# A change to a kernel

A Trainium2 kernel in Tile for eight cores. Each change is traced through the code before it is run; then its result is given, and at the end why.

## The inputs

From the reference program:

~~~python
kernel_name = 'mk_prb_d1_jaxref_r4_728603'
~~~

The reference program's inputs, by name, type and shape, before any split over the cores:

~~~text
L0_attn_x: bfloat16 [16, 1024, 256]
L0_attn_log_A: bfloat16 [256, 32]
L0_attn_B_w: bfloat16 [32, 256]
L0_attn_B_b: bfloat16 [32]
L0_attn_C_w: bfloat16 [32, 256]
L0_attn_C_b: bfloat16 [32]
L0_attn_D_skip: bfloat16 [256]
L0_attn_dt_w: bfloat16 [256, 256]
L0_attn_dt_b: bfloat16 [256]
L0_ffn_wg: bfloat16 [256, 8]
L0_ffn_w1: bfloat16 [8, 256, 1024]
L0_ffn_b1: bfloat16 [8, 1024]
L0_ffn_w2: bfloat16 [8, 1024, 256]
L0_ffn_b2: bfloat16 [8, 256]
~~~

## The kernel

This version passes the check below. Parts that the changes do not touch are left out, as marked.

~~~python
import numpy as np
import concourse.bass as bass
import concourse.tile as tile
from concourse import mybir
from concourse.kernels.custom_comms.mesh import tile_mesh_allgather_device
BF = mybir.dt.bfloat16
F32 = mybir.dt.float32
I32 = mybir.dt.int32
U32 = mybir.dt.uint32
ACTF = mybir.ActivationFunctionType
OP = mybir.AluOpType
AX = mybir.AxisListType
NCORE = 8
S = 1024
D = 256
NST = 32
E = 8
H = 1024
NT = 16
CAP = 4096
NSLOT_T = 39
NG = 4
GN = NST // NG
def input_shard_spec():
    return {"L0_attn_x": (("core_a", "core_b", "hbm"), None, None)}
def kernel(tc: tile.TileContext, ins: dict, outs: list) -> None:
    nc = tc.nc
# ... lines 28 to 34 stand in the diff
    iota8_d = nc.inline_tensor(np.arange(8, dtype=np.float32)[None, :], name="c_iota8")
    iotaj_d = nc.inline_tensor(
        np.repeat(np.arange(40, dtype=np.float32), 8)[None, :], name="c_iotaj"
    )
    before_d = nc.inline_tensor(np.tril(np.ones((8, 8), np.float32), -1), name="c_before")
    from contextlib import ExitStack
    with ExitStack() as stk:
        cst = stk.enter_context(tc.tile_pool(name="cst", bufs=1))
        big = stk.enter_context(tc.tile_pool(name="big", bufs=1))
        tmp = stk.enter_context(tc.tile_pool(name="tmp", bufs=2))
        rep = stk.enter_context(tc.tile_pool(name="rep", bufs=GN + 2))
        lop = stk.enter_context(tc.tile_pool(name="lop", bufs=3))
        ysp = stk.enter_context(tc.tile_pool(name="ysp", bufs=2 * NG + 1))
        ffp = stk.enter_context(tc.tile_pool(name="ffp", bufs=2))
        dr = stk.enter_context(tc.tile_pool(name="dr", bufs=1, space=bass.MemoryType.DRAM))
        psU = stk.enter_context(tc.psum_pool(name="psU", bufs=2))
        psY = stk.enter_context(tc.psum_pool(name="psY", bufs=1))
        psM = stk.enter_context(tc.psum_pool(name="psM", bufs=2))
# ... lines 53 to 67 stand in the diff
        nc.gpsimd.affine_select(
# ... lines 69 to 115 stand in the diff
        bcT = cst.tile([128, 2, 64], BF, name="bcT")
        pt = mtile([128, 2, D], BF)
        for k in range(2):
            for m in range(2):
                nc.tensor.transpose(pt[:, k, m * 128 : (m + 1) * 128], dtw[:, m, k * 128 : (k + 1) * 128], ident[:])
        nc.scalar.copy(wT[:], pt[:])
        pt = mtile([128, 2, 64], BF)
# ... lines 123 to 136 stand in the diff
            for i in range(lo, hi):
                st = tmp.tile([128, nc.vector.BN_STATS_DIM], F32, name="bnst", bufs=8)
                nc.vector.bn_stats(st[:], x_sb[:, i, :])
                sts.append(st)
            for i in range(lo, hi):
                nc.vector.bn_aggr(mv[:, i, :], sts[i - lo][:])
            lv = tmp.tile([128, 8], F32, name="lv")
            nc.scalar.activation(lv[:, 0 : hi - lo], mv[:, lo:hi, 1], ACTF.Ln, bias=eps[:])
            nc.scalar.activation(rstd[:, lo:hi], lv[:, 0 : hi - lo], ACTF.Exp, scale=-0.5)
        def normalise(lo, hi):
            for i in range(lo, hi):
                nc.vector.tensor_scalar(
                    xn[:, i, :], x_sb[:, i, :], mv[:, i, 0:1], rstd[:, i : i + 1], OP.subtract, OP.mult
                )
        def flip(dst, src, lo):
            p = mtile([128, 2, 512], BF)
            for k in range(2):
                for j in range(4):
                    nc.tensor.transpose(
                        p[:, k, j * 128 : (j + 1) * 128], src[:, lo + j, k * 128 : (k + 1) * 128], ident[:]
                    )
            nc.scalar.copy(dst[:, :, lo * 128 : (lo + 4) * 128], p[:])
        dt = big.tile([128, 2, NT * 128], F32, name="dt")
        wTok = big.tile([128, NT, D], BF, name="wTok")
        b_sb = big.tile([128, NT, NST], BF, name="b_sb")
        c_dram = [dr.tile([NST, S], BF, name="c_dram%d" % s) for s in range(2)]
        def proj_b(s, nb):
            pb = mtile([128, 4, NST])
            lo = s * 8 + nb * 4
            for j in range(4):
                for k in range(2):
                    nc.tensor.matmul(
                        pb[:, j, :],
                        lhsT=xnT[:, k, (lo + j) * 128 : (lo + j + 1) * 128],
                        rhs=bcT[:, k, 0:32],
                        start=k == 0,
                        stop=k == 1,
                    )
            nc.vector.tensor_tensor(
# ... lines 176 to 182 stand in the diff
                    nc.tensor.matmul(
                        pc[:],
                        lhsT=bcT[:, k, 32:64],
                        rhs=xnT[:, k, s * 1024 + nb * 512 : s * 1024 + (nb + 1) * 512],
# ... lines 187 to 196 stand in the diff
            for k in range(2):
                nc.tensor.matmul(
                    z[:], lhsT=wT[:, k, hf * 128 : (hf + 1) * 128], rhs=xnT[:, k, cols], start=k == 0, stop=k == 1
                )
            a = tmp.tile([128, 512], F32, name="sp_a")
            r = tmp.tile([128, 512], F32, name="sp_r")
            nc.scalar.activation(a[:], z[:], ACTF.Abs, bias=dtb_f[:, hf : hf + 1])
            if eng is nc.vector:
                nc.vector.tensor_scalar(r[:], z[:], dtb_f[:, hf : hf + 1], 0.0, OP.add, OP.max)
            else:
                nc.scalar.activation(r[:], z[:], ACTF.Relu, bias=dtb_f[:, hf : hf + 1])
            return a, r
        def dt_f(s, hf, nb, eng, a, r):
            cols = slice(s * 1024 + nb * 512, s * 1024 + (nb + 1) * 512)
            nc.scalar.activation(a[:], a[:], ACTF.Exp, scale=-1.0)
            nc.scalar.activation(a[:], a[:], ACTF.Ln, bias=1.0)
            eng.tensor_tensor(dt[:, hf, cols], r[:], a[:], OP.add)
            w = tmp.tile([128, 512], BF, name="w")
            eng.tensor_tensor(w[:], dt[:, hf, cols], xnT[:, hf, cols], OP.mult)
            return w
        def proj_w(s, hf, nb, w):
            p = mtile([128, 4, 128], BF)
            for j in range(4):
                nc.tensor.transpose(p[:, j, :], w[:, j * 128 : (j + 1) * 128], ident[:])
            lo = s * 8 + nb * 4
            nc.scalar.copy(wTok[:, lo : lo + 4, hf * 128 : (hf + 1) * 128], p[:])
        y_parts = {}
        reps = {}
        cost = {"P": 0.0, "D": 0.0}
        def rep_load(s, n):
            nc.sync.dma_start(
                out=reps[s, n][0][:],
                in_=c_dram[s][n : n + 1, :].partition_broadcast(128).rearrange("p o t -> p (o t)"),
            )
        def rep_tiles(s, n, load=True):
            cr = rep.tile([128, 1024], BF, name="cr")
            dg = rep.tile([128, 8, 128], BF, name="dg")
            nc.gpsimd.affine_select(
                out=dg[:],
                in_=b_sb[:, s * 8 : (s + 1) * 8, n : n + 1].to_broadcast([128, 8, 128]),
                pattern=[[0, 8], [1, 128]],
                compare_op=OP.is_equal,
                fill=0.0,
                base=0,
                channel_multiplier=-1,
            )
            cost["P"] += 1.05
            reps[s, n] = cr, dg
            if load:
# ... lines 246 to 253 left out
        for lo, hi in CUTS:
            units += [(1, NG - 1, hf, (NG - 1) * GN + q, lo, hi) for hf in range(2) for q in range(GN)]
            ends.append(len(units) - 1)
        NU = len(units)
        carry = cst.tile([128, 2 * GN], BF, name="carry")
        y_last = {}
        ab, uu, hh, hcs, ys_ps = {}, {}, {}, {}, {}
        def emit_a(i):
            s, g, hf, n, lo, hi = units[i]
            t = lop.tile([128, 1024], F32, name="ab", tag="abar", bufs=4)
            nc.scalar.activation(
                t[:, 0 : hi - lo], dt[:, hf, s * 1024 + lo : s * 1024 + hi], ACTF.Exp, scale=negA[:, hf, n : n + 1]
            )
            ab[i] = t
# ... lines 268 to 278 left out
                )
            uu[i] = u
        def emit_s(i):
            s, g, hf, n, lo, hi = units[i]
            w = hi - lo
            h = lop.tile([128, 1024], BF, name="h", tag="h", bufs=4)
            c = hf * GN + n % GN
            nc.vector.tensor_tensor_scan(
                h[:, 0:w], ab.pop(i)[:, 0:w], uu.pop(i)[:, 0:w],
                0.0 if lo == 0 else carry[:, c : c + 1], OP.mult, OP.add,
            )
            if hi < 1024:
                nc.vector.tensor_copy(carry[:, c : c + 1], h[:, w - 1 : w])
                cost["D"] += 0.06
            hh[i] = h
            cost["D"] += 0.06 + 2.133 * w / 1024
        def emit_h(i, eng):
            s, g, hf, n, lo, hi = units[i]
            w = hi - lo
            hc = lop.tile([128, 1024], BF, name="hc", tag="hc", bufs=4)
            eng.tensor_tensor(hc[:, 0:w], hh.pop(i)[:, 0:w], reps[s, n][0][:, lo:hi], OP.mult)
            hcs[i] = hc
        def emit_n(i):
            s, g, hf, n, lo, hi = units[i]
            q = n - g * GN
            w = hi - lo
            blocks = [(b, min(b + 512, w)) for b in range(0, w, 512)]
            if q == 0:
                ys_ps[0] = [psY.tile([128, 512], F32, name="y%d" % nb) for nb in range(len(blocks))]
            hc = hcs.pop(i)
            for nb, (b0, b1) in enumerate(blocks):
                nc.tensor.matmul(
                    ys_ps[0][nb][:, 0 : b1 - b0], lhsT=ident[:], rhs=hc[:, b0:b1],
                    start=q == 0, stop=q == GN - 1,
                )
            if q == GN - 1:
                ys = ysp.tile([128, 1024], BF, name="ys")
                for nb, (b0, b1) in enumerate(blocks):
                    nc.scalar.copy(ys[:, b0:b1], ys_ps[0][nb][:, 0 : b1 - b0])
                if w == 1024:
                    y_parts[s, hf, g] = ys
                else:
                    for j in range(lo // 128, hi // 128):
                        y_last[hf, j] = ys[:, j * 128 - lo : (j + 1) * 128 - lo]
        gate = cst.tile([128, NT, 2], F32, name="gate")
        slot = cst.tile([128, NT, 2], I32, name="slot")
        te = cst.tile([1, 40], I32, name="te")
        xd = dr.tile([40 * 128, D], BF, name="xd")
        od = dr.tile([40 * 128, D], BF, name="od")
# ... lines 328 to 338 stand in the diff
                in_=zero[:].unsqueeze(1).to_broadcast([128, 10, 1024]),
            )
            R["xT"] = big.tile([128, 2, NT * 128], BF, name="xT", tag="xT")
        def router_1():
            xT = R["xT"]
            pl = mtile([128, NT + 1, E])
            for j in range(NT):
                for k in range(2):
                    nc.tensor.matmul(
                        pl[:, j, :], lhsT=xT[:, k, j * 128 : (j + 1) * 128], rhs=wg[:, k, :], start=k == 0, stop=k == 1
# ... lines 349 to 354 stand in the diff
            t1 = r_tile("t1", sh)
            nc.vector.tensor_tensor(
                t1[:], mv[:, :, 0:1].to_broadcast(sh), cs[:].unsqueeze(1).to_broadcast(sh), OP.mult
            )
            nc.vector.tensor_tensor(lg[:], pl[:, 0:NT, :], t1[:], OP.subtract)
            nc.vector.tensor_tensor(lg[:], lg[:], rstd[:].unsqueeze(2).to_broadcast(sh), OP.mult)
            r_tile("mx", [128, NT, 8])
            r_tile("ix", [128, NT, 8], U32)
            cost["D"] += 0.9
        def router_2(lo):
            for j in range(lo, lo + 8):
                nc.vector.max(R["mx"][:, j, :], R["lg"][:, j, :])
            for j in range(lo, lo + 8):
                nc.vector.max_index(R["ix"][:, j, :], R["mx"][:, j, :], R["lg"][:, j, :])
            cost["D"] += 1.25
        def router_3():
            mx, ix = R["mx"], R["ix"]
            ed = r_tile("ed", [128, NT])
            nc.vector.tensor_tensor(ed[:], mx[:, :, 1], mx[:, :, 0], OP.subtract)
            nc.scalar.activation(ed[:], ed[:], ACTF.Exp)
            ixf = r_tile("ixf", [128, NT, 2])
            nc.vector.tensor_copy(ixf[:], ix[:, :, 0:2])
            mask = r_tile("mask", sh4, BF)
            for k in range(2):
                nc.vector.tensor_tensor(
# ... lines 380 to 388 stand in the diff
            nc.tensor.matmul(pp[:, 0, :, :].rearrange("p i c -> p (i c)"), lhsT=upper[:], rhs=mflat, start=True, stop=True)
            nc.tensor.matmul(pp[:, 1, :, :].rearrange("p i c -> p (i c)"), lhsT=ones[:], rhs=mflat, start=True, stop=True)
            tot = r_tile("tot", [128, NT, 2 * E])
            pre = r_tile("pre", sh4)
            nc.scalar.copy(tot[:], pp[:, 1, :, :])
# ... lines 394 to 400 stand in the diff
                nc.vector.tensor_copy(nx[:, 0:stp, :], cum[:, 0:stp, :])
                nc.vector.tensor_tensor(nx[:, stp:, :], cum[:, stp:, :], cum[:, : NT - stp, :], OP.add)
                cum = nx
            grand = r_tile("grand", [128, 2, E])
            nc.vector.tensor_copy(grand[:], cum[:, NT - 1, :].rearrange("p (k e) -> p k e", k=2))
            pref = pre[:].rearrange("p i k e -> p i (k e)")
            nc.vector.tensor_tensor(pref, pref, cum[:], OP.add)
            nc.vector.tensor_tensor(pref, pref, tot[:], OP.subtract)
            every = r_tile("every", [128, 8, 2 * E])
            tile_mesh_allgather_device(
                tc, every[:], grand[:].rearrange("p k e -> p (k e)"), "R p f -> S p R f", replica_groups=groups
            )
            cost["D"] += 2.3
        def router_5():
            grand, pre, mask = R["grand"], R["pre"], R["mask"]
            ne = r_tile("ne", [128, E])
            nc.vector.tensor_tensor(ne[:], grand[:, 0, :], grand[:, 1, :], OP.add)
            nc.vector.tensor_scalar(ne[:], ne[:], 127.0, None, OP.add)
            nti = r_tile("nti", [128, E], I32)
            nc.vector.tensor_copy(nti[:], ne[:])
            nc.vector.tensor_single_scalar(nti[:], nti[:], 7, OP.arith_shift_right)
            ntf = r_tile("ntf", [128, E])
            nc.vector.tensor_copy(ntf[:], nti[:])
            one8 = r_tile("one8", [128, E])
            nc.vector.memset(one8[:], 1.0)
            inc = r_tile("inc", [128, E])
            nc.vector.tensor_tensor_scan(inc[:], one8[:], ntf[:], 0.0, OP.mult, OP.add)
            off = r_tile("off", [128, 2, E])
            nc.vector.tensor_tensor(off[:, 0, :], inc[:], ntf[:], OP.subtract)
            nc.vector.tensor_scalar(off[:, 0, :], off[:, 0, :], 128.0, None, OP.mult)
            nc.vector.tensor_tensor(off[:, 1, :], off[:, 0, :], grand[:, 0, :], OP.add)
            t2 = tmp.tile(sh4, F32, name="t2", tag="cum0", bufs=1)
            nc.vector.tensor_tensor(t2[:], pre[:], off[:].unsqueeze(1).to_broadcast(sh4), OP.add)
            nc.vector.tensor_tensor(t2[:], t2[:], mask[:], OP.mult)
# ... lines 435 to 442 stand in the diff
            nc.vector.tensor_copy(te[:], tef[:])
            cost["D"] += 3.0
        scattered = []
        def scatter(j):
            for k in range(2):
                w = nc.gpsimd.indirect_dma_start(
                    out=xd[:, :],
                    out_offset=bass.IndirectOffsetOnAxis(ap=slot[:, j, k : k + 1].bitcast(U32), axis=0),
                    in_=xn[:, j, :],
                    in_offset=None,
                )
                tc.declare_no_dep(w.ins, group="scatter", reason="the slots of two scatters differ")
                tc.add_to_no_dep_group("scatter", w.ins)
                scattered.append(w)
# ... lines 457 to 463 stand in the diff
                gp[:].rearrange("p k e -> p (k e)"), tv[:].rearrange("p r c -> p c r"), axis=AX.X, op=OP.add
            )
            all0 = r_tile("all0", [128, E])
            nc.vector.tensor_reduce(all0[:], every[:, :, 0:E].rearrange("p r e -> p e r"), axis=AX.X, op=OP.add)
            nc.vector.tensor_tensor(gp[:, 1, :], gp[:, 1, :], all0[:], OP.add)
            nc.vector.tensor_tensor(pre[:], pre[:], gp[:].unsqueeze(1).to_broadcast(sh4), OP.add)
            nc.vector.tensor_tensor(pre[:], pre[:], mask[:], OP.mult)
            loc = r_tile("loc", [128, NT, 2])
            nc.vector.tensor_reduce(loc[:], pre[:], axis=AX.X, op=OP.add)
            nc.vector.tensor_scalar(loc[:], loc[:], float(CAP), None, OP.is_lt)
            nc.vector.tensor_tensor(gate[:, :, 0], den[:], loc[:, :, 0], OP.mult)
            nc.vector.tensor_tensor(ed[:], ed[:], den[:], OP.mult)
# ... lines 476 to 518 stand in the diff
                start=True, stop=False, skip_group_check=True,
            )
            for c in range(4):
                for k in range(2):
# ... lines 523 to 536 stand in the diff
                nc.tensor.matmul(p[:], lhsT=hT[:, c, :], rhs=w2s[:, c, :], start=False, stop=c == 7)
            o = ffp.tile([128, D], BF, name="o_sb")
            nc.scalar.copy(o[:], p[:])
            nc.sync.dma_start(out=od[j * 128 : (j + 1) * 128, :], in_=o[:])
# ... lines 541 to 566 stand in the diff
                nc.tensor.matmul(
                    p[:, hf * 128 : (hf + 1) * 128], lhsT=xnT[:, hf, i * 128 : (i + 1) * 128], rhs=diagD[:, hf, :],
                    start=False, stop=False, skip_group_check=True,
                )
            for hf in range(2):
                for g in gs:
                    nc.tensor.matmul(
                        p[:, hf * 128 : (hf + 1) * 128],
                        lhsT=y_parts[s, hf, g][:, j * 128 : (j + 1) * 128],
                        rhs=ident[:],
                        start=False, stop=hf == 1 and g == gs[-1], skip_group_check=True,
                    )
            nc.scalar.copy(of[s][:, j, :], p[:])
        def experts(i, more):
            s, j = divmod(i, 8)
            p = mtile([128, D])
# ... lines 583 to 591 stand in the diff
            p = mtile([128, D])
            nc.tensor.matmul(p[:], lhsT=ident[:], rhs=of[1][:, j, :], start=True, stop=False, skip_group_check=True)
            for hf in range(2):
                nc.tensor.matmul(
                    p[:, hf * 128 : (hf + 1) * 128],
                    lhsT=y_last[hf, j],
                    rhs=ident[:],
                    start=False, stop=hf == 1, skip_group_check=True,
                )
            nc.scalar.copy(of[1][:, j, :], p[:])
        def send(s, pr):
            every = ffp.tile([128, NCORE, 2 * D], BF, name="every", tag="w12")
            tile_mesh_allgather_device(
                tc, every[:], of[s][:, 2 * pr : 2 * pr + 2, :].rearrange("p j d -> p (j d)"),
                "R p f -> S p R f", replica_groups=groups,
            )
            o4 = out[:, :, :].rearrange("(r s) (j p) d -> s j p r d", s=2, p=128)
            for q in range(2):
                nc.sync.dma_start(out=o4[s, 2 * pr + q], in_=every[:, :, q * D : (q + 1) * D])
        ET = mybir.EngineType
        todo = {}
# ... lines 613 to 647 stand in the diff
                    ws[hf, nb] = dt_f(1, hf, nb, nc.gpsimd, *dt_z(1, hf, nb, nc.gpsimd))
                    cost["P"] += 2.5
                at(steps, dt1)
                at(steps + 4, lambda hf=hf, nb=nb: proj_w(1, hf, nb, ws.pop((hf, nb))))
                steps += 4
        at(steps + 2, proj_b, 1, 0)
# ... lines 654 to 676 stand in the diff
            for pr in range(lo // 256, hi // 256):
                at(e + 3, send, 1, pr)
        with tc.manual_schedule(engines={ET.PE, ET.Activation, ET.DVE, ET.Pool}):
            V = nc.vector
# ... lines 681 to 686 stand in the diff
            flip(xnT, xn, 4)
            proj_b(0, 0)
            proj_w(0, 0, 0, w00)
            z01 = dt_z(0, 0, 1, V)
            proj_b(0, 1)
            w01 = dt_f(0, 0, 1, V, *z01)
            for n in range(GN):
                rep_tiles(0, n, load=False)
            emit_a(0)
            proj_w(0, 0, 1, w01)
            emit_u(0)
            emit_a(1)
            proj_c(0)
            for n in range(GN):
                rep_load(0, n)
            emit_u(1)
            emit_a(2)
            cost["P"] = 4.0
            cost["D"] = 0.0
            late = []
            lag = []
            for i in range(NU):
                w = (units[i][5] - units[i][4]) / 1024
                emit_s(i)
                for fn in late:
                    fn()
                late = []
                if cost["P"] + 2.08 * w <= cost["D"] + 1.0:
                    emit_h(i, nc.gpsimd)
                    cost["P"] += 0.07 + 2.01 * w
# ... lines 717 to 724 stand in the diff
                    emit_u(i + 2)
                q = i % (2 * GN)
                nxt = i // (2 * GN) + 1
                if nxt < 2 * NG:
                    s2, g2 = divmod(nxt, NG)
                    if 5 <= q < 7:
# ... lines 731 to 737 stand in the diff
            emit_n(NU - 2)
            emit_n(NU - 1)
            for i in sorted(todo):
                for fn, args in todo[i]:
                    fn(*args)
~~~

## The check

Each version is built for the chip and then run in the instruction-level simulator with its race detector on. The run must end, and the outputs must be finite and agree with the reference within bounds. A version can fail by a data race, a semaphore race, a deadlock, NaN or inf, wrong values, a read of memory that it has not written, or a refusal by the build. The simulator fills memory that was never written with NaN and refuses most reads of bytes that still belong to an earlier tile. Tile gives a tile its slot at its first write; tiles of one tag take their slots in the order in which the code first writes them, while other ready work may be reordered; a deadlock over slots is found when the kernel is built.

## Change 1, to the kernel above

~~~diff
--- before.py
+++ after.py
@@ -28,7 +28,6 @@
     x = ins["L0_attn_x"]
     out = outs[0]
     groups = [list(range(NCORE))]
-    upper_d = nc.inline_tensor(np.triu(np.ones((128, 128), np.float32), 1), name="c_upper")
     sel_d = nc.inline_tensor(
         np.kron(np.eye(8, dtype=np.float32), np.ones((1, 128), np.float32)), name="c_sel"
     )
@@ -53,15 +52,47 @@
         def mtile(shape, dt=F32):
             return psM.tile(shape, dt, name="m", tag="m")
         nc.scalar.preload_act_table_set("natural_log_exp_and_others")
-        x_sb = big.tile([128, NT, D], BF, name="x_sb")
-        for s in range(2):
-            for q in range(2):
-                eng = nc.sync if q == 0 else nc.scalar
-                lo = s * 8 + q * 4
-                eng.dma_start(
-                    out=x_sb[:, lo : lo + 4, :],
-                    in_=x[s, q * 512 : (q + 1) * 512, :].rearrange("(i p) d -> p i d", p=128),
-                )
+        x_sb = big.tile([128, NT, D], BF, name="x_sb", tag="x_sb")
+        def load_x(eng, s, q):
+            lo = s * 8 + q * 4
+            eng.dma_start(
+                out=x_sb[:, lo : lo + 4, :],
+                in_=x[s, q * 512 : (q + 1) * 512, :].rearrange("(i p) d -> p i d", p=128),
+            )
+        load_x(nc.sync, 0, 0)
+        dtw = tmp.tile([128, 2, D], BF, name="dtw", bufs=1)
+        nc.scalar.dma_start(out=dtw[:], in_=ins["L0_attn_dt_w"][:, :].rearrange("(k p) d -> p k d", p=128))
+        load_x(nc.scalar, 0, 1)
+        bcw = tmp.tile([64, D], BF, name="bcw", bufs=1)
+        nc.scalar.dma_start(out=bcw[0:32, :], in_=ins["L0_attn_B_w"][:, :])
+        nc.scalar.dma_start(out=bcw[32:64, :], in_=ins["L0_attn_C_w"][:, :])
+        dtb = cst.tile([128, 2], BF, name="dtb")
+        nc.sync.dma_start(out=dtb[:], in_=ins["L0_attn_dt_b"][:].rearrange("(k p) -> p k", p=128))
+        logA = tmp.tile([128, 2, NST], BF, name="logA", bufs=1)
+        nc.sync.dma_start(out=logA[:], in_=ins["L0_attn_log_A"][:, :].rearrange("(k p) n -> p k n", p=128))
+        bb = cst.tile([128, NST], BF, name="bb")
+        nc.sync.dma_start(
+            out=bb[:],
+            in_=ins["L0_attn_B_b"][:].rearrange("(o n) -> o n", o=1).partition_broadcast(128).rearrange("p o n -> p (o n)"),
+        )
+        cb = cst.tile([32, 1], BF, name="cb")
+        nc.sync.dma_start(out=cb[:], in_=ins["L0_attn_C_b"][:].rearrange("(p o) -> p o", o=1))
+        load_x(nc.sync, 1, 0)
+        load_x(nc.sync, 1, 1)
+        wg = cst.tile([128, 2, E], BF, name="wg")
+        nc.sync.dma_start(out=wg[:], in_=ins["L0_ffn_wg"][:, :].rearrange("(k p) e -> p k e", p=128))
+        dsk = cst.tile([128, 2], BF, name="dsk")
+        nc.sync.dma_start(out=dsk[:], in_=ins["L0_attn_D_skip"][:].rearrange("(k p) -> p k", p=128))
+        iota8 = cst.tile([128, 8], F32, name="iota8")
+        nc.sync.dma_start(out=iota8[:], in_=iota8_d[0:1, :].partition_broadcast(128).rearrange("p o e -> p (o e)"))
+        iotaj = cst.tile([1, 40, 8], BF, name="iotaj")
+        nc.gpsimd.memset(iotaj[:], 0.0)
+        pid = nc.sync.partition_id()
+        before = cst.tile([128, 8], F32, name="before")
+        nc.sync.dma_start(
+            out=before[:],
+            in_=before_d[bass.ds(pid, 1), :].partition_broadcast(128).rearrange("p o e -> p (o e)"),
+        )
         ones = cst.tile([128, 128], BF, name="ones")
         nc.gpsimd.memset(ones[:], 1.0)
         ident = cst.tile([128, 128], BF, name="ident")
@@ -69,47 +100,25 @@
             out=ident[:], in_=ones[:], pattern=[[1, 128]], compare_op=OP.is_equal, fill=0.0, base=0, channel_multiplier=-1
         )
         upper = cst.tile([128, 128], BF, name="upper")
-        nc.gpsimd.dma_start(out=upper[:], in_=upper_d[:, :])
+        nc.gpsimd.affine_select(
+            out=upper[:], in_=ones[:], pattern=[[1, 128]], compare_op=OP.is_gt, fill=0.0, base=0, channel_multiplier=-1
+        )
         sel = cst.tile([128, 1024], BF, name="sel")
-        nc.vector.memset(sel[:], 0.0)
+        nc.gpsimd.memset(sel[:], 0.0)
         nc.gpsimd.dma_start(out=sel[0:8, :], in_=sel_d[:, :])
-        iota8 = cst.tile([128, 8], F32, name="iota8")
-        nc.sync.dma_start(out=iota8[:], in_=iota8_d[0:1, :].partition_broadcast(128).rearrange("p o e -> p (o e)"))
-        iotaj = cst.tile([1, 40, 8], F32, name="iotaj")
-        nc.sync.dma_start(out=iotaj[:], in_=iotaj_d[0:1, :].rearrange("o (j e) -> o j e", e=8))
-        pid = nc.sync.partition_id()
-        before = cst.tile([128, 8], F32, name="before")
-        nc.sync.dma_start(
-            out=before[:],
-            in_=before_d[bass.ds(pid, 1), :].partition_broadcast(128).rearrange("p o e -> p (o e)"),
-        )
-        dtw = tmp.tile([128, 2, D], BF, name="dtw", bufs=1)
-        nc.scalar.dma_start(out=dtw[:], in_=ins["L0_attn_dt_w"][:, :].rearrange("(k p) d -> p k d", p=128))
-        bcw = tmp.tile([64, D], BF, name="bcw", bufs=1)
-        nc.scalar.dma_start(out=bcw[0:32, :], in_=ins["L0_attn_B_w"][:, :])
-        nc.scalar.dma_start(out=bcw[32:64, :], in_=ins["L0_attn_C_w"][:, :])
-        wg = cst.tile([128, 2, E], BF, name="wg")
-        nc.sync.dma_start(out=wg[:], in_=ins["L0_ffn_wg"][:, :].rearrange("(k p) e -> p k e", p=128))
-        dtb = cst.tile([128, 2], BF, name="dtb")
-        nc.sync.dma_start(out=dtb[:], in_=ins["L0_attn_dt_b"][:].rearrange("(k p) -> p k", p=128))
-        dsk = cst.tile([128, 2], BF, name="dsk")
-        nc.sync.dma_start(out=dsk[:], in_=ins["L0_attn_D_skip"][:].rearrange("(k p) -> p k", p=128))
-        cb = cst.tile([32, 1], BF, name="cb")
-        nc.sync.dma_start(out=cb[:], in_=ins["L0_attn_C_b"][:].rearrange("(p o) -> p o", o=1))
-        bb = cst.tile([128, NST], BF, name="bb")
-        nc.sync.dma_start(
-            out=bb[:],
-            in_=ins["L0_attn_B_b"][:].rearrange("(o n) -> o n", o=1).partition_broadcast(128).rearrange("p o n -> p (o n)"),
-        )
-        logA = tmp.tile([128, 2, NST], BF, name="logA", bufs=1)
-        nc.sync.dma_start(out=logA[:], in_=ins["L0_attn_log_A"][:, :].rearrange("(k p) n -> p k n", p=128))
+        nc.gpsimd.dma_start(out=iotaj[:], in_=iotaj_d[0:1, :].rearrange("o (j e) -> o j e", e=8))
         negA = cst.tile([128, 2, NST], F32, name="negA")
-        nc.scalar.activation(negA[:], logA[:], ACTF.Exp)
-        nc.gpsimd.tensor_scalar(negA[:], negA[:], -1.0, None, OP.mult)
         dtb_f = cst.tile([128, 2], F32, name="dtb_f")
         nc.gpsimd.tensor_copy(dtb_f[:], dtb[:])
         cb_f = cst.tile([32, 1], F32, name="cb_f")
-        nc.gpsimd.tensor_copy(cb_f[:], cb[:])
+        dsk_f = cst.tile([128, 2], F32, name="dsk_f")
+        diagD = cst.tile([128, 2, 128], BF, name="diagD")
+        def late_consts():
+            nc.gpsimd.tensor_copy(cb_f[:], cb[:])
+            nc.gpsimd.tensor_scalar(negA[:], negA[:], -1.0, None, OP.mult)
+            nc.gpsimd.tensor_copy(dsk_f[:], dsk[:])
+            for k in range(2):
+                nc.gpsimd.tensor_scalar(diagD[:, k, :], ident[:], dsk_f[:, k : k + 1], None, OP.mult)
         eps = cst.tile([128, 1], F32, name="eps")
         nc.vector.memset(eps[:], 1e-5)
         wT = cst.tile([128, 2, D], BF, name="wT")
@@ -123,14 +132,9 @@
         for k in range(2):
             nc.tensor.transpose(pt[:, k, :], bcw[:, k * 128 : (k + 1) * 128], ident[0:64, 0:64])
         nc.scalar.copy(bcT[:], pt[:])
-        diagD = cst.tile([128, 2, 128], BF, name="diagD")
-        dsk_f = cst.tile([128, 2], F32, name="dsk_f")
-        nc.gpsimd.tensor_copy(dsk_f[:], dsk[:])
-        for k in range(2):
-            nc.gpsimd.tensor_scalar(diagD[:, k, :], ident[:], dsk_f[:, k : k + 1], None, OP.mult)
         mv = cst.tile([128, NT, 2], F32, name="mv")
         rstd = cst.tile([128, NT], F32, name="rstd")
-        xn = big.tile([128, NT, D], BF, name="xn")
+        xn = big.tile([128, NT, D], BF, name="xn", tag="xn")
         xnT = big.tile([128, 2, NT * 128], BF, name="xnT")
         def stats(lo, hi):
             sts = []
@@ -176,7 +180,6 @@
                 b_sb[:, lo : lo + 4, :], pb[:], bb[:].unsqueeze(1).to_broadcast([128, 4, NST]), OP.add
             )
         def proj_c(s):
-            c_sb = tmp.tile([32, 1024], BF, name="c_sb", bufs=1)
             for nb in range(2):
                 pc = mtile([32, 512])
                 for k in range(2):
@@ -187,10 +190,9 @@
                         start=k == 0,
                         stop=k == 1,
                     )
-                nc.scalar.activation(
-                    c_sb[:, nb * 512 : (nb + 1) * 512], pc[:], ACTF.Identity, bias=cb_f[:, 0:1]
-                )
-            nc.sync.dma_start(out=c_dram[s][:, :], in_=c_sb[:])
+                c_sb = tmp.tile([32, 512], BF, name="c_sb", tag="w")
+                nc.scalar.activation(c_sb[:], pc[:], ACTF.Identity, bias=cb_f[:, 0:1])
+                nc.sync.dma_start(out=c_dram[s][:, nb * 512 : (nb + 1) * 512], in_=c_sb[:])
         def dt_z(s, hf, nb, eng):
             cols = slice(s * 1024 + nb * 512, s * 1024 + (nb + 1) * 512)
             z = mtile([128, 512])
@@ -328,11 +330,11 @@
         R = {}
         sh = [128, NT, E]
         sh4 = [128, NT, 2, E]
-        def r_tile(name, shape, dt_=F32):
-            R[name] = tmp.tile(shape, dt_, name="r_" + name, bufs=1)
+        def r_tile(name, shape, dt_=F32, tag=None):
+            R[name] = tmp.tile(shape, dt_, name="r_" + name, tag=tag or "r_" + name, bufs=1)
             return R[name]
         def router_0():
-            zero = ffp.tile([128, 1024], BF, name="zero", tag="hT")
+            zero = ffp.tile([128, 1024], BF, name="zero", tag="hT", bufs=3)
             nc.gpsimd.memset(zero[:], 0.0)
             nc.sync.dma_start(
                 out=xd[:, :].rearrange("(a p b) d -> p a (b d)", p=128, b=4),
@@ -349,6 +351,9 @@
                     )
             for k in range(2):
                 nc.tensor.matmul(pl[:, NT, :], lhsT=ones[:], rhs=wg[:, k, :], start=k == 0, stop=k == 1)
+            R["pl"] = pl
+        def router_1b():
+            pl = R["pl"]
             cs = r_tile("cs", [128, E])
             nc.vector.tensor_copy(cs[:], pl[:, NT, :])
             lg = r_tile("lg", sh)
@@ -380,9 +385,6 @@
                     mask[:, :, k, :], iota8[:].unsqueeze(1).to_broadcast(sh),
                     ixf[:, :, k : k + 1].to_broadcast(sh), OP.is_equal,
                 )
-            den = r_tile("den", [128, NT])
-            nc.vector.tensor_scalar(den[:], ed[:], 1.0, None, OP.add)
-            nc.vector.reciprocal(den[:], den[:])
             pp = mtile([128, 2, NT, 2 * E])
             R["pp"] = pp
             mflat = mask[:].rearrange("p i k e -> p (i k e)")
@@ -394,7 +396,10 @@
             nc.scalar.copy(pre[:].rearrange("p i k e -> p i (k e)"), pp[:, 0, :, :])
             cost["D"] += 1.0
         def router_4():
-            tot, pre = R["tot"], R["pre"]
+            tot, pre, ed = R["tot"], R["pre"], R["ed"]
+            den = r_tile("den", [128, NT])
+            nc.vector.tensor_scalar(den[:], ed[:], 1.0, None, OP.add)
+            nc.vector.reciprocal(den[:], den[:])
             cum = tot
             for lv, stp in enumerate((1, 2, 4, 8)):
                 nx = tmp.tile([128, NT, 2 * E], F32, name="cum%d" % (lv % 2), tag="cum%d" % (lv % 2), bufs=1)
@@ -435,8 +440,10 @@
             slf = r_tile("slf", [128, NT, 2])
             nc.vector.tensor_reduce(slf[:], t2[:], axis=AX.X, op=OP.add)
             nc.vector.tensor_copy(slot[:], slf[:])
-            tge = r_tile("tge", [1, 40, 8])
-            nc.vector.tensor_tensor(tge[:], iotaj[:], inc[0:1, :].unsqueeze(1).to_broadcast([1, 40, 8]), OP.is_ge)
+            incb = r_tile("incb", [1, E], BF)
+            nc.vector.tensor_copy(incb[:], inc[0:1, :])
+            tge = r_tile("tge", [1, 40, 8], BF, tag="r_tot")
+            nc.vector.tensor_tensor(tge[:], iotaj[:], incb[0:1, :].unsqueeze(1).to_broadcast([1, 40, 8]), OP.is_ge)
             tef = r_tile("tef", [1, 40])
             nc.vector.tensor_reduce(tef[:], tge[:], axis=AX.X, op=OP.add)
             nc.vector.tensor_scalar(tef[:], tef[:], 7.0, None, OP.min)
@@ -457,7 +464,7 @@
             cost["P"] += 1.95
         def router_6():
             every, pre, mask, ed, den = (R[k] for k in ("every", "pre", "mask", "ed", "den"))
-            tv = r_tile("tv", [128, 8, 2 * E])
+            tv = r_tile("tv", [128, 8, 2 * E], tag="r_t1")
             nc.vector.tensor_tensor(tv[:], every[:], before[:].unsqueeze(2).to_broadcast([128, 8, 2 * E]), OP.mult)
             gp = r_tile("gp", [128, 2, E])
             nc.vector.tensor_reduce(
@@ -476,43 +483,56 @@
             nc.vector.tensor_tensor(gate[:, :, 1], ed[:], loc[:, :, 1], OP.mult)
             cost["D"] += 1.8
         w1, b1, w2, b2 = (ins["L0_ffn_" + k] for k in ("w1", "b1", "w2", "b2"))
-        bias_t = [cst.tile([128, 128 + D], BF, name="bias%d" % k) for k in range(2)]
+        bias_t = [cst.tile([128, 128 + D], BF, name="bias%d" % k) for k in range(4)]
         for t in bias_t:
-            nc.vector.memset(t[:], 0.0)
+            nc.gpsimd.memset(t[:], 0.0)
         row0 = cst.tile([128, 128], BF, name="row0")
-        nc.vector.memset(row0[:], 0.0)
-        nc.vector.memset(row0[0:1, :], 1.0)
+        nc.gpsimd.memset(row0[:], 0.0)
+        nc.gpsimd.memset(row0[0:1, :], 1.0)
         F = {}
         def ffn_load(j):
             ev = nc.sync.value_load(te[0:1, j : j + 1], min_val=0, max_val=7)
-            w12 = ffp.tile([128, 4096], BF, name="w12", tag="w12")
+            if j % 4 < 2:
+                w12 = ffp.tile([128, 4096], BF, name="w12", tag="w12")
+            else:
+                w12 = big.tile([128, 4096], BF, name="w12", tag="xn" if j % 4 == 2 else "x_sb")
             w1s = w12[:, 0:2048].rearrange("p (k h) -> p k h", k=2)
             w2s = w12[:, 2048:4096].rearrange("p (k d) -> p k d", k=8)
             nc.sync.dma_start(out=w1s, in_=w1[bass.ds(ev, 1), :, :].rearrange("o (k p) h -> p (o k) h", p=128))
             nc.sync.dma_start(out=w2s, in_=w2[bass.ds(ev, 1), :, :].rearrange("o (k p) d -> p (o k) d", p=128))
-            bs = bias_t[j % 2]
+            bs = bias_t[j % 4]
             nc.sync.dma_start(out=bs[0:8, 0:128], in_=b1[bass.ds(ev, 1), :].rearrange("o (k p) -> (o k) p", p=128))
             nc.sync.dma_start(out=bs[0:1, 128:], in_=b2[bass.ds(ev, 1), :])
-            xg = ffp.tile([128, D], BF, name="xg")
-            rd = nc.sync.dma_start(out=xg[:], in_=xd[j * 128 : (j + 1) * 128, :])
+            F[j] = [w1s, w2s, bs]
+        G = {}
+        def ffn_rows(p):
+            n = min(2, NSLOT_T - 2 * p)
+            xg = ffp.tile([128, 2, D], BF, name="xg", bufs=2)
+            rd = nc.sync.dma_start(
+                out=xg[:, 0:n, :], in_=xd[2 * p * 128 : (2 * p + n) * 128, :].rearrange("(a p) d -> p a d", p=128)
+            )
             for w in scattered:
                 tc.add_manual_dep(
                     rd.ins, w.ins.name,
                     mybir.DependencyInfo(mybir.DependencyClass.Sync, mybir.DependencyReason.DATA),
                     reason="rows of the slots",
                 )
-            F[j] = [w1s, w2s, bs, xg]
-        def ffn_flip(j):
-            xg = F[j][3]
-            p = mtile([128, 2, 128], BF)
-            for k in range(2):
-                nc.tensor.transpose(p[:, k, :], xg[:, k * 128 : (k + 1) * 128], ident[:])
-            xgT = ffp.tile([128, 2, 128], BF, name="xgT")
-            nc.scalar.copy(xgT[:], p[:])
-            hT = ffp.tile([128, 8, 128], BF, name="hT")
-            F[j] += [xgT, hT]
+            G[p] = xg
+        def ffn_flip(p):
+            xg = G[p]
+            n = min(2, NSLOT_T - 2 * p)
+            t = mtile([128, 2, 2, 128], BF)
+            for a in range(n):
+                for k in range(2):
+                    nc.tensor.transpose(t[:, a, k, :], xg[:, a, k * 128 : (k + 1) * 128], ident[:])
+            xgT = ffp.tile([128, 2, 2, 128], BF, name="xgT", bufs=2)
+            nc.scalar.copy(xgT[:, 0:n], t[:, 0:n])
+            G[p] = xgT
         def ffn_up(j, q):
-            w1s, w2s, bs, xg, xgT, hT = F[j]
+            if q == 0:
+                F[j].append(ffp.tile([128, 8, 128], BF, name="hT", bufs=3))
+            w1s, w2s, bs, hT = F[j]
+            xgT = G[j // 2]
             p = mtile([128, 4, 128])
             nc.tensor.matmul(
                 p[:].rearrange("p a b -> p (a b)"), lhsT=bs[:, 0:128], rhs=sel[:, q * 512 : (q + 1) * 512],
@@ -523,14 +543,14 @@
                     nc.tensor.matmul(
                         p[:, c, :],
                         lhsT=w1s[:, k, (q * 4 + c) * 128 : (q * 4 + c + 1) * 128],
-                        rhs=xgT[:, k, :],
+                        rhs=xgT[:, j % 2, k, :],
                         start=False,
                         stop=k == 1 and c == 3,
                         skip_group_check=True,
                     )
             nc.scalar.activation(hT[:, q * 4 : (q + 1) * 4, :], p[:], ACTF.Relu)
         def ffn_down(j):
-            w1s, w2s, bs, xg, xgT, hT = F.pop(j)
+            w1s, w2s, bs, hT = F.pop(j)
             p = mtile([128, D])
             nc.tensor.matmul(p[:], lhsT=row0[:], rhs=bs[:, 128:], start=True, stop=False)
             for c in range(8):
@@ -541,26 +561,31 @@
         of = {}
         gath = {}
         def gather(i):
+            if i % 8 == 0:
+                gath["all"] = big.tile([128, 16, D], BF, name="go", tag="xn" if i == 0 else "x_sb")
             for k in range(2):
-                go = ffp.tile([128, D], BF, name="go", bufs=6)
+                go = gath["all"][:, (i % 8) * 2 + k, :]
                 nc.gpsimd.indirect_dma_start(
-                    out=go[:],
+                    out=go,
                     out_offset=None,
                     in_=od[:, :],
                     in_offset=bass.IndirectOffsetOnAxis(ap=slot[:, i, k : k + 1].bitcast(U32), axis=0),
                 )
-                dgt = ffp.tile([128, 128], BF, name="dgt", bufs=6)
-                nc.scalar.activation(dgt[:], ident[:], ACTF.Copy, scale=gate[:, i, k : k + 1])
-                gath[i, k] = go, dgt
+                gath[i, k] = go
             cost["P"] += 1.95
         def begin():
             both = big.tile([128, 2, 8, D], BF, name="both", tag="xT")
             of[0], of[1] = both[:, 0, :, :], both[:, 1, :, :]
+        xs = {}
+        def load_again(i):
+            s, j = divmod(i, 8)
+            xs[i] = ffp.tile([128, D], BF, name="xs")
+            nc.sync.dma_start(out=xs[i][:], in_=x[s, j * 128 : (j + 1) * 128, :])
         def stem(i, more):
             s, j = divmod(i, 8)
             gs = range(NG) if s == 0 else range(NG - 1)
             p = mtile([128, D])
-            nc.tensor.matmul(p[:], lhsT=ident[:], rhs=x_sb[:, i, :], start=True, stop=False, skip_group_check=True)
+            nc.tensor.matmul(p[:], lhsT=ident[:], rhs=xs.pop(i)[:], start=True, stop=False, skip_group_check=True)
             if more:
                 nc.tensor.matmul(p[:], lhsT=ident[:], rhs=of[s][:, j, :], start=False, stop=False, skip_group_check=True)
             for hf in range(2):
@@ -583,9 +608,11 @@
             if more:
                 nc.tensor.matmul(p[:], lhsT=ident[:], rhs=of[s][:, j, :], start=True, stop=False, skip_group_check=True)
             for k in range(2):
-                go, dgt = gath.pop((i, k))
+                go = gath.pop((i, k))
+                dgt = ffp.tile([128, 128], BF, name="dgt", bufs=4)
+                nc.scalar.activation(dgt[:], ident[:], ACTF.Copy, scale=gate[:, i, k : k + 1])
                 nc.tensor.matmul(
-                    p[:], lhsT=dgt[:], rhs=go[:], start=k == 0 and not more, stop=k == 1, skip_group_check=True
+                    p[:], lhsT=dgt[:], rhs=go, start=k == 0 and not more, stop=k == 1, skip_group_check=True
                 )
             nc.scalar.copy(of[s][:, j, :], p[:])
         def total_last(j):
@@ -613,35 +640,40 @@
         def at(i, fn, *args):
             todo.setdefault(i, []).append((fn, args))
         R0 = 6
-        F0 = R0 + 28
+        F0 = R0 + 30
         ws = {}
-        def dt0(nb):
-            ws["h", nb] = dt_f(0, 1, nb, nc.vector, *dt_z(0, 1, nb, nc.vector))
+        def z0(nb):
+            ws["z", nb] = dt_z(0, 1, nb, nc.vector)
+        def f0(nb):
+            ws["h", nb] = dt_f(0, 1, nb, nc.vector, *ws.pop(("z", nb)))
         def w0(nb):
             proj_w(0, 1, nb, ws.pop(("h", nb)))
-        at(0, dt0, 0)
-        at(1, w0, 0)
-        at(1, dt0, 1)
-        at(2, w0, 1)
+        at(0, z0, 0)
+        at(1, f0, 0)
+        at(1, z0, 1)
+        at(2, w0, 0)
+        at(2, f0, 1)
+        at(3, w0, 1)
         at(3, stats, 8, 12)
         at(4, stats, 12, 16)
         at(4, normalise, 8, 12)
         at(5, normalise, 12, 16)
-        at(R0 + 1, flip, xnT, xn, 8)
-        at(R0 + 2, flip, xnT, xn, 12)
         at(R0, router_0)
         for q in range(4):
             at(R0 + 1 + q, lambda q=q: flip(R["xT"], x_sb, q * 4))
         at(R0 + 5, router_1)
-        at(R0 + 6, router_2, 0)
-        at(R0 + 7, router_2, 8)
-        at(R0 + 8, router_3)
-        at(R0 + 9, router_4)
-        at(R0 + 11, router_5)
+        at(R0 + 6, flip, xnT, xn, 8)
+        at(R0 + 6, router_1b)
+        at(R0 + 7, router_2, 0)
+        at(R0 + 8, router_2, 8)
+        at(R0 + 8, flip, xnT, xn, 12)
+        at(R0 + 9, router_3)
+        at(R0 + 10, router_4)
+        at(R0 + 12, router_5)
         for j in range(NT):
-            at(R0 + 12 + (j * 4) // 5, scatter, j)
-        at(R0 + 14, router_6)
-        steps = F0 - 3
+            at(R0 + 13 + (j * 4) // 5, scatter, j)
+        at(R0 + 16, router_6)
+        steps = F0 - 4
         for hf in range(2):
             for nb in range(2):
                 def dt1(hf=hf, nb=nb):
@@ -654,23 +686,27 @@
         at(steps + 3, proj_b, 1, 1)
         at(steps + 3, proj_c, 1)
         for j in range(NSLOT_T):
-            f = F0 + (3 * j) // 2
-            at(f - 2, ffn_load, j)
-            at(f - 1, ffn_flip, j)
-            at(f, ffn_up, j, 0)
-            at(f, ffn_up, j, 1)
-            at(f + 1, ffn_down, j)
-        G0 = F0 + (3 * NSLOT_T) // 2 + 3
+            f = 4 * F0 + 7 * j
+            if j % 2 == 0:
+                at(f // 4 - 4, ffn_rows, j // 2)
+                at(f // 4 - 2, ffn_flip, j // 2)
+            at(f // 4 - 3, ffn_load, j)
+            at(f // 4, ffn_up, j, 0)
+            at((f + 3) // 4, ffn_up, j, 1)
+            at((f + 8) // 4, ffn_down, j)
+        G0 = F0 + (7 * NSLOT_T) // 4 + 3
         at(66, begin)
         for j in range(8):
+            at(65 + j, load_again, j)
             at(67 + j, stem, j, False)
-        for j in range(NT):
-            at(G0 + j, gather, j)
-            at(G0 + j + 3, experts, j, j < 8)
         for pr in range(4):
             at(G0 + 8 + 3 * pr, send, 0, pr)
         for j in range(8):
-            at(115 + j, stem, 8 + j, True)
+            at(112 + j // 2, load_again, 8 + j)
+            at(114 + j // 2, stem, 8 + j, False)
+        for j in range(NT):
+            at(G0 + j, gather, j)
+            at(G0 + j + 3, experts, j, True)
         for (lo, hi), e in zip(CUTS, ends):
             for j in range(lo // 128, hi // 128):
                 at(e + 3, total_last, j)
@@ -681,6 +717,8 @@
             stats(0, 4)
             normalise(0, 4)
             flip(xnT, xn, 0)
+            nc.scalar.activation(negA[:], logA[:], ACTF.Exp)
+            late_consts()
             stats(4, 8)
             normalise(4, 8)
             w00 = dt_f(0, 0, 0, V, *dt_z(0, 0, 0, V))
@@ -717,8 +755,6 @@
                 else:
                     late.append(lambda i=i: emit_h(i, nc.vector))
                     cost["D"] += 0.07 + 0.54 * w
-                if i + 3 < NU:
-                    emit_a(i + 3)
                 if i >= 2:
                     emit_n(i - 2)
                 if i + 2 < NU:
@@ -731,7 +767,12 @@
                         rep_tiles(s2, g2 * GN + q - 5)
                     elif 9 <= q < 15:
                         rep_tiles(s2, g2 * GN + q - 7)
-                for fn, args in todo.pop(i, []):
+                work = todo.pop(i, [])
+                for fn, args in work[:1]:
+                    fn(*args)
+                if i + 3 < NU:
+                    emit_a(i + 3)
+                for fn, args in work[1:]:
                     fn(*args)
             for fn in late:
                 fn()
~~~

### Trace

1. Hunks in order.
   - `upper_d` is removed; `upper` is built by `affine_select`.
   - Input loads are reordered; `x_sb` and `xn` get tags in `big`.
   - `iotaj` becomes BF, filled by a Pool memset and DMA. The `sel` memset moves to Pool.
   - negA, cb_f, dsk_f and diagD move into the manual block.
   - `c_sb` becomes two [32,512] tiles of tag `w`.
   - `r_tile` takes tags: `tge` on `r_tot`, `tv` on `r_t1`. `zero`/`hT` get bufs=3. `router_1` is split; `den` moves.
   - There are four `bias_t`; w12 also uses tags `xn` and `x_sb`. Rows are loaded and flipped in pairs (`xg`, `xgT`).
   - `go` becomes one 16-row tile on `xn`, then `x_sb`. `dgt` is made in `experts`; stems reload x through `xs`.
   - The step table changes, and `emit_a(i+3)` comes after the first work item.

2. Constants. `affine_select` keeps where j - p > 0, with the pattern and multiplier of `ident`. That is ones where column > row, which is `np.triu(...,1)`. `iotaj` is F32 in DRAM and BF in SBUF, a casting DMA. The Trainium skill (DMA page) allows a cast only from GpSimd, and the line is `nc.gpsimd.dma_start`. Values 0..39 and tile counts up to 39 are exact in bf16. `tef` stays F32, and the reduce accumulates in F32.

3. Moved constants. Does anything read negA, diagD or cb_f before it is written? In the manual block the negA Exp and `late_consts()` follow `flip(xnT, xn, 0)`. The first `emit_a(0)`, `proj_c(0)` and stems all come later. `dtb_f` stays early, before `dt_z`. Pool scales negA after the ACT Exp through a tracked dependency. Closed.

4. Tag `w`, 2 slots. Opening order: w00, w01, c_sb, c_sb. `proj_w(0,0,0,w00)` and `proj_w(0,0,1,w01)` both precede `proj_c(0)`, so each c_sb finds a freed slot. Steps 1 and 2 write w, consumed at 2 and 3. For s=1, dt1 runs at 32, 36, 40, 44 and proj_w at 36..48; `proj_c(1)` is at 51. At 36 the older proj_w is inserted before dt1. `c_dram` is written in halves covering 0..1024; the s=1 rep tiles begin at i=53 (nxt=4, q=5), after 51. Closed.

5. Delayed dt. GN = 8, so hf=1 starts at unit 8. `emit_a(8)` comes at i=5 and `emit_u(8)` at i=6. f0 runs at 1 and 2, w0 at 2 and 3. Both columns of dt and wTok are present. Unit 64 has `emit_a` at 61 against dt complete at 44 and wTok at 48. Each `emit_a` still precedes its `emit_s` by three trips; abar has 4 slots, and unit i+3 needs the slot freed by `emit_s(i-1)`. No cycle.

6. Tag `m`, 2 slots. `pl` stays open from step 11 to `router_1b` at 12, with one flip tile between; that flip takes the other slot and is copied out by ACT. No third tile is needed before `pl` is read. The paired flip tile is 2*2*128*2 = 1024 bytes, within a bank.

7. Router tags. `tot` is last read in `router_4` (step 16); `tge` is written in `router_5` (18), 640 bytes in 1024. `t1` is last read in `router_1b`; `tv` comes at 22, both 512 bytes. `den` is made in `router_4` from `ed` before `router_6`. None overlaps.

8. FFN order, F0 = 36, f = 144 + 7j. j=0: rows at 32, load 33, flip 34, up 36, down 38. The last scatter is at 19 + 12 = 31, so `scattered` is full before rows 0. j=2 loads at 36 into the `xn` slot: xn's last readers are those scatters and the flip at 14. j=3 loads at 38 into `x_sb`, last read by `flip(R["xT"], ...)` at 10. Could a weight load overwrite xn while a scatter DMA still reads it? The no-dep group names only scatters against each other; the slot's release depends on all accessors of xn. Closed.

9. Reuse. Load j falls near f/4 - 3 and down j-4 near f/4 - 5, so the slot of j%4 and `bias_t[j % 4]` are free in program order. Middle j=20: f=284, load 68; down(16) at (256+8)//4 = 66. Last j=38: load 99, up 102, down 104. hT: up of j+1 comes about 2 steps after up of j and at most two are live against 3 slots. xgT of pair p is last read near f/4 + 2.5, pair p+2 is written at about f/4 + 5. Pair 19 has n=1 and rows 4864..4992, within 5120; only `xgT[:, 0]` is read.

10. Gathers. G0 = 36 + 68 + 3 = 107. `go` 0..7 takes `xn` after w12 j=38 (down 104); `go` for 8..15 takes `x_sb` at 115 after j=35 (down 99). Each tile is 16*256*2 = 8 KiB, equal to x_sb, xn and w12. Index (i%8)*2+k covers 0..15, each written by a gather before experts reads it three steps later. `od` writes come before the gathers and are tracked.

11. `xs`, 2 slots. First half: load 0 at 65, 1 at 66; at 67 `stem` 0 is inserted before load 2. Second half: loads 8, 9 at 112 and 10, 11 at 113, but stems 8, 9 run only at 114. Does load 10, held for a slot, stop the SP queue for ever? What frees it is PE's stem 8. Stem 8 needs xs 8 (earlier), y_parts up to unit 111 (emit_n at 113), and the PE and ACT work before it: experts up to 113, fed by Pool gathers of `od` stored by 104. None needs an SP transfer issued after load 10. At 114 stems are inserted before loads 12, 13. So it is a delay, not a cycle.

12. Output sums. Stem writes `of[1]` at 114..117 with more=False, experts 8..15 add at 118..125. The first cut ends no earlier than unit 127 (16 units from 112), so total_last begins at 130 or later; CUTS itself is left out. Stem 0 at 67 follows emit_n(63) at 65. The ysp count is 9; y_parts of s=0 are read until 74, and the tenth tile is needed at 81. Reloaded x rows `j*128` match x_sb's index i.

13. Space. Additions (bias 1.5 KiB, hT 2, xg 1, xgT 1, xs 1) are offset by go 3, c_sb 2, dgt 0.5, tge 1.25, tv 0.5 and iotaj 0.6 KiB. Growth is near nothing.

14. Weighing. No certain fault remains. The riskiest access is w12 and `go` in the slots of `xn` and `x_sb`; stems now read `xs.pop(i)` instead of x_sb, and all earlier readers precede by program order with tracked release. The xs double load is the next risk and is closed in step 11. The forecast is a pass.

Verdict before the run: it passes the check (chance of passing: 82 in 100).

### Result

The version passed the check.

## Why change 1 passed

A near version deadlocked:

~~~text
concourse.bass_interp.DeadlockException: Deadlock detected!
Tile go_5465 (needed by I-5468, InstDMACopy from kernel.py::566) is waiting for a slot of tag 'go' (without tag= or offset=, a tile's tag is its name) of pool 'ffp' (bufs=4); all of that tag's slots are held by go_5392, go_5398, go_5427, go_5433.
Tile dgt_5469 (needed by I-5470, InstActivation from kernel.py::573) is waiting for a slot of tag 'dgt' (without tag= or offset=, a tile's tag is its name) of pool 'ffp' (bufs=4); all of that tag's slots are held by dgt_5396, dgt_5402, dgt_5431, dgt_5437.
[cut]
~~~

From that version to this one:

~~~diff
--- before.py
+++ after.py
@@ -562,15 +562,15 @@
         gath = {}
         def gather(i):
+            if i % 8 == 0:
+                gath["all"] = big.tile([128, 16, D], BF, name="go", tag="xn" if i == 0 else "x_sb")
             for k in range(2):
-                go = ffp.tile([128, D], BF, name="go", bufs=4)
+                go = gath["all"][:, (i % 8) * 2 + k, :]
                 nc.gpsimd.indirect_dma_start(
-                    out=go[:],
+                    out=go,
                     out_offset=None,
                     in_=od[:, :],
                     in_offset=bass.IndirectOffsetOnAxis(ap=slot[:, i, k : k + 1].bitcast(U32), axis=0),
                 )
-                dgt = ffp.tile([128, 128], BF, name="dgt", bufs=4)
-                nc.scalar.activation(dgt[:], ident[:], ACTF.Copy, scale=gate[:, i, k : k + 1])
-                gath[i, k] = go, dgt
+                gath[i, k] = go
             cost["P"] += 1.95
         def begin():
@@ -609,7 +609,9 @@
                 nc.tensor.matmul(p[:], lhsT=ident[:], rhs=of[s][:, j, :], start=True, stop=False, skip_group_check=True)
             for k in range(2):
-                go, dgt = gath.pop((i, k))
+                go = gath.pop((i, k))
+                dgt = ffp.tile([128, 128], BF, name="dgt", bufs=4)
+                nc.scalar.activation(dgt[:], ident[:], ACTF.Copy, scale=gate[:, i, k : k + 1])
                 nc.tensor.matmul(
-                    p[:], lhsT=dgt[:], rhs=go[:], start=k == 0 and not more, stop=k == 1, skip_group_check=True
+                    p[:], lhsT=dgt[:], rhs=go, start=k == 0 and not more, stop=k == 1, skip_group_check=True
                 )
             nc.scalar.copy(of[s][:, j, :], p[:])
~~~

The easiest place to break was the lead of the gathers over the experts. With G0 = 107, gathers 0, 1 and 2 are issued at steps 107 to 109, and `experts` 0, the first reader, comes at 110. Six rows of `go` are then open at once.

The near version gave `go` and `dgt` `bufs=4` in `ffp`, and wrote both in `gather`. Its message shows four holders, two gathers' worth, with a third gather's `go_5465` (a Pool DMA) and `dgt_5469` (an ACT activation) both waiting. Those writes precede the `experts` that frees a slot. The rule is the message's: a tile waits for a slot of its tag. The message is cut, and what is printed does not show why the PE reads could not go ahead.

Here `gath["all"]` is one tile for eight gathers, so gathers 1 to 7 need no new slot. The dgt line moved into `experts`, next to its matmul: two per call, four slots. The tile takes the `xn` slot at 107, after `ffn_down(38)` at 104, and `x_sb` at 115, after `ffn_down(35)` at 99. The earlier kernel was protected by `bufs=6`, exactly three gathers.

On a chip. No chip run of this version is shown, and a pass in the simulator leaves that open.

The trace in hindsight. The forecast was right. Step 10 decided it: both `go` slots are free when taken, and the index covers 0 to 15. It did not count the lead of three gathers, nor that `dgt`, cut from six slots to four, is now written in `experts`; that is the risk the near run shows. Step 12 rested on `CUTS`, which is left out; the pass settles that doubt for the simulator, as it does the `xs` double load of step 11 and the space estimate of step 13.

To carry over. When tiles are opened some steps ahead of their reader under a manual schedule, count the tiles of each tag opened before their reader against `bufs`, on every engine that writes them, and where they exceed it check whether the read that frees a slot depends on work behind the waiting write; here three gathers of two open six.
